# A change to a kernel

A Trainium2 kernel in Tile for eight cores. Each change is traced through the code before it is run; then its result is given, and at the end why.

## The inputs

From the reference program:

~~~python
kernel_name = 'mk_seq_postln_d1_jaxref_r4_790da4'
~~~

The reference program's inputs, by name, type and shape, before any split over the cores:

~~~text
L0_attn_x: bfloat16 [2, 2048, 256]
L0_attn_norm_w: bfloat16 [256]
L0_attn_norm_b: bfloat16 [256]
L0_attn_in_proj_w: bfloat16 [1024, 256]
L0_attn_conv_w: bfloat16 [512, 1, 4]
L0_attn_conv_b: bfloat16 [512]
L0_attn_x_proj_w: bfloat16 [33, 512]
L0_attn_dt_w: bfloat16 [512, 1]
L0_attn_dt_b: bfloat16 [512]
L0_attn_A_log: bfloat16 [512, 16]
L0_attn_D_skip: bfloat16 [512]
L0_attn_out_proj_w: bfloat16 [256, 512]
L0_ffn_router_w: bfloat16 [256, 8]
L0_ffn_router_b: bfloat16 [8]
L0_ffn_w1: bfloat16 [8, 256, 1024]
L0_ffn_b1: bfloat16 [8, 1024]
L0_ffn_w2: bfloat16 [8, 1024, 256]
L0_ffn_b2: bfloat16 [8, 256]
~~~

## The kernel

This version passes the check below.

~~~python
import numpy as np
import ml_dtypes
from concourse import mybir
import concourse.bass as bass
F = mybir.dt.float32
B = mybir.dt.bfloat16
A = mybir.ActivationFunctionType
O = mybir.AluOpType
ALL = [list(range(8))]
NP = 4
T = 128
CAP = 640
EPS = 1e-5
NE = 8
def input_shard_spec():
    return {}
def _consts():
    ident = np.eye(128, dtype=np.float32)
    tri = np.triu(np.ones((128, 128), np.float32))
    red = np.zeros((128, 256), np.float32)
    for dd in range(8):
        red[dd * 16:dd * 16 + 16, 120 + dd] = 1
    ones = np.ones((128, 128), np.float32)
    c = np.concatenate([ident, 2 * ident, tri, ones, red], 1)
    return c.astype(ml_dtypes.bfloat16)
def _percore():
    t = np.zeros((8, 128, 160), np.float32)
    for r in range(8):
        t[r, :, 0] = 1.0 if r > 0 else 0.0
        for q in range(r):
            t[r, q, 32:160] = 1.0
    return t.astype(ml_dtypes.bfloat16)
def kernel(tc, ins, outs):
    nc = tc.nc
    v, s, g, pe = nc.vector, nc.scalar, nc.gpsimd, nc.tensor
    I = {k[3:] if k.startswith("L0_") else k: a[tuple(slice(None) for _ in a.shape)] for k, a in ins.items()}
    pid = nc.sync.partition_id()
    cdram = nc.inline_tensor(_consts(), name="ctab")
    pdram = nc.inline_tensor(_percore(), name="ptab")
    from contextlib import ExitStack
    with ExitStack() as st:
        cp = st.enter_context(tc.sbuf_pool(name="const", bufs=1))
        wk = st.enter_context(tc.sbuf_pool(name="work", bufs=2))
        sc = st.enter_context(tc.sbuf_pool(name="scan", bufs=3))
        pc3 = st.enter_context(tc.sbuf_pool(name="piece", bufs=4))
        tp = st.enter_context(tc.sbuf_pool(name="tmp", bufs=1))
        ps_gen = st.enter_context(tc.psum_pool(name="psg", bufs=4))
        ps_y = st.enter_context(tc.psum_pool(name="psy", bufs=1))
        ps_o = st.enter_context(tc.psum_pool(name="pso", bufs=2))
        ps_a = st.enter_context(tc.psum_pool(name="psa", bufs=1))
        with tc.manual_schedule(engines={mybir.EngineType.Activation, mybir.EngineType.DVE, mybir.EngineType.Pool, mybir.EngineType.PE}):
            _body(tc, nc, I, outs, pid, cdram, pdram, cp, wk, sc, pc3, tp, ps_gen, ps_y, ps_o, ps_a)
def _body(tc, nc, I, outs, pid, cdram, pdram, cp, wk, sc, pc3, tp, ps_gen, ps_y, ps_o, ps_a):
    v, s, g, pe = nc.vector, nc.scalar, nc.gpsimd, nc.tensor
    def setE():
        s.preload_act_table_set("natural_log_exp_and_others")
    def setS():
        s.preload_act_table_set("silu_and_others")
    def setG():
        s.preload_act_table_set("gelu_and_others")
    setE()
    xf = I["attn_x"].flatten_outer_dims()
    xv = xf.rearrange("(p r t) d -> p r t d", p=NP, r=8)
    ct = cp.tile([128, 4 * 128 + 256], B, name="ct")
    ident, ident2, tri, ones = (ct[:, k * 128:(k + 1) * 128] for k in range(4))
    red = ct[:, 512:768]
    x_sb = cp.tile([128, NP, 256], B, name="x_sb")
    xh_sb = [cp.tile([6, 256], B, name=f"xh{j}") for j in range(2)]
    vb = cp.tile([128, 16], B, name="vb")
    cw_b = cp.tile([128, 4, 4], B, name="cw_b")
    pad = cp.tile([128, 1024], B, name="pad")
    al_b = cp.tile([128, 4, 2], B, name="al_b")
    pt = cp.tile([128, 160], B, name="pt")
    rw = cp.tile([128, 2, NE], B, name="rw")
    rb = cp.tile([128, NE], B, name="rb")
    b2 = cp.tile([NE, 256], B, name="b2")
    eps = cp.tile([128, 1], F, name="eps")
    mhalf = cp.tile([128, 1], F, name="mhalf")
    one64 = cp.tile([128, 1], F, name="one64")
    mv = cp.tile([128, NP + 2, 2], F, name="mv")
    rs = cp.tile([128, NP + 2], F, name="rs")
    xwT = cp.tile([128, 4, 128], B, name="xwT")
    wi_n = wk.tile([128, 8, 256], B, name="wi_n", tag="oa", bufs=1)
    xw_n = wk.tile([33, 512], B, name="xw_n", tag="k1", bufs=18)
    wo_n = [wk.tile([128, 4, 128], B, name="wo_n", tag="k1", bufs=18) for _ in range(2)]
    w1 = cp.tile([128, NE, 2, 1024], B, name="w1")
    pre_w = cp.tile([128, 4096], B, name="pre_w", tag="w2_3")
    wiT = pre_w[:, :2048].rearrange("p (k c) -> p k c", k=2)
    diag = pre_w[:, 2048:].rearrange("p (a c) -> p a c", a=16)
    w2 = []
    pmask = pt[:, 0:1]
    ltsel = pt[:8, 32:160]
    v.memset(xwT[:], 0.0)
    v.memset(eps[:], EPS)
    v.memset(mhalf[:], -0.5)
    v.memset(mv[:], 1.0)
    v.memset(one64[:], 0.0)
    v.memset(one64[64:65, :], 1.0)
    v.memset(rb[:], 0.0)
    v.memset(pad[:], 0.0)
    zero = cp.tile([128, 256], B, name="zero")
    v.memset(zero[:], 0.0)
    warm = ps_o.tile([128, 256], F, name="po")
    def warm_up(n, cols):
        for _ in range(n):
            pe.matmul(warm[:, :cols], zero[:, :128], zero[:, :cols], start=True, stop=True)
    warm_up(22, 256)
    wiv = I["attn_in_proj_w"].rearrange("(a p) d -> p a d", p=128)
    nc.scalar.dma_start(ct[:, :128], cdram[:, :128])
    def halo_load(p):
        dst = xh_sb[p // 2][3 * (p % 2):3 * (p % 2) + 3, :]
        if p == 0:
            prev = (pid + 7) % 8
            nc.sync.dma_start(dst, xv[0, bass.ds(prev, 1), 125:128, :].rearrange("o t d -> (o t) d"))
        else:
            nc.sync.dma_start(dst, xf[bass.ds(pid * 128 + (p * 1024 - 3), 3), :])
    nc.sync.dma_start(x_sb[:, 0, :], xv[0, bass.ds(pid, 1), :, :].rearrange("o t d -> t (o d)"))
    halo_load(0)
    halo_load(1)
    nc.sync.dma_start(wi_n[:, :4], wiv[:, :4])
    nc.sync.dma_start(wi_n[:, 4:], wiv[:, 4:])
    nc.sync.dma_start(x_sb[:, 1, :], xv[1, bass.ds(pid, 1), :, :].rearrange("o t d -> t (o d)"))
    nc.sync.dma_start(pt[:], pdram[bass.ds(pid, 1), :, :].rearrange("o p c -> p (o c)"))
    g.dma_start(vb[:, 0:2], I["attn_norm_w"].rearrange("(k p) -> p k", p=128))
    g.dma_start(vb[:, 2:4], I["attn_norm_b"].rearrange("(k p) -> p k", p=128))
    g.dma_start(cw_b[:], I["attn_conv_w"].rearrange("(a p) o k -> p a (o k)", p=128))
    g.dma_start(xw_n[:], I["attn_x_proj_w"])
    g.dma_start(ct[:, 128:], cdram[:, 128:])
    nc.scalar.dma_start(pad[0:1, :512], I["attn_dt_w"].rearrange("c o -> o c"))
    nc.scalar.dma_start(pad[64:65, :512], I["attn_dt_b"].rearrange("(o c) -> o c", o=1))
    nc.scalar.dma_start(pad[0:1, 512:], I["attn_conv_b"].rearrange("(o c) -> o c", o=1))
    nc.scalar.dma_start(vb[:, 4:8], I["attn_D_skip"].rearrange("(k p) -> p k", p=128))
    def load_weights(c, eng):
        e, w = 2 * (c % 4), c // 4
        if w == 0:
            eng.dma_start(w1[:, e:e + 2].rearrange("p e k h -> p (e k) h"),
                          I["ffn_w1"][e:e + 2].rearrange("e (k p) h -> p (e k) h", p=128))
        else:
            t = cp.tile([128, 16, 256], B, name=f"w2_{e // 2}")
            w2.append(t)
            eng.dma_start(t[:], I["ffn_w2"][e:e + 2].rearrange("e (q p) d -> p (e q) d", p=128))
    R = {}
    def fold_load(c, eng):
        if c == 1:
            R[2 * c], R[2 * c + 1] = (sc.tile([128, 1024], B, name="da", bufs=8)[:] for _ in range(2))
        else:
            t = wk.tile([128, 2, 1024], B, name=f"r{c}", tag="oa" if c == 2 else "r3", bufs=1)
            R[2 * c], R[2 * c + 1] = t[:, 0, :], t[:, 1, :]
        if c == 1:
            for e in (2 * c, 2 * c + 1):
                eng.dma_start(R[e], I["ffn_w1"][e, 0:1, :].broadcast_to([128, 1024]))
        else:
            eng.dma_start(t[:], I["ffn_w1"][2 * c:2 * c + 2, 0, :].rearrange("(o e) h -> o e h", o=1).broadcast_to([128, 2, 1024]))
        if c != 1:
            load_weights(c, eng)
    def fold(e, eng=v):
        eng.tensor_tensor(w1[:, e], w1[:, e], R.pop(e)[:, None, :].broadcast_to([128, 2, 1024]), O.subtract)
    def fold_bias(c):
        g.dma_start(w1[0:1, 4 * c:4 * c + 4, 0, :], I["ffn_b1"][4 * c:4 * c + 4, :].rearrange("(o e) h -> o e h", o=1))
    def tr_ps(shape):
        return ps_gen.tile(shape, B, name="g")
    def layer_stats(dst, src, P):
        st6 = wk.tile([P, 6], F, name="st6")
        v.bn_stats(st6[:], src)
        v.bn_aggr(dst, st6[:])
    def rstd(c0, c1):
        s.activation(rs[:, c0:c1], mv[:, c0:c1, 1], A.Ln, bias=eps[:])
        s.activation(rs[:, c0:c1], rs[:, c0:c1], A.Exp, scale=-0.5)
    MC = {0: 0, 1: 2, 2: 3, 3: 4}
    HCOL = (1, 5)
    layer_stats(mv[:, 0, :], x_sb[:, 0, :], 128)
    rstd(0, 1)
    vf = cp.tile([128, 4], F, name="vf")
    xnh = cp.tile([6, 256], B, name="xnh")
    hT = cp.tile([128, 2, NP * 3], B, name="hT")
    nw, nb = vf[:, 0:2], vf[:, 2:4]
    def halo(j):
        v.tensor_scalar(xnh[:], xh_sb[j][:], mv[:6, HCOL[j], 0:1], rs[:6, HCOL[j]:HCOL[j] + 1], O.subtract, O.mult)
        ph = tr_ps([128, 2, 16])
        for k in range(2):
            pe.transpose(ph[:, k, :6], xnh[:, k * 128:(k + 1) * 128], ident[:6, :6])
        yield
        for k in range(2):
            v.tensor_scalar(hT[:, k, 6 * j:6 * j + 6], ph[:, k, :6], nw[:, k:k + 1], nb[:, k:k + 1], O.mult, O.add)
        v.tensor_tensor(hT[:, :, 6 * j:6 * j + 3], hT[:, :, 6 * j:6 * j + 3], pmask[:, :, None].broadcast_to([128, 2, 3]), O.mult)
        yield
    PIECE = [dict() for _ in range(NP)]
    def preA(p):
        d = PIECE[p]
        xn = wk.tile([128, 256], B, name="xn")
        v.tensor_scalar(xn[:], x_sb[:, p, :], mv[:, MC[p], 0:1], rs[:, MC[p]:MC[p] + 1], O.subtract, O.mult)
        pw = tr_ps([128, 2, 128])
        for k in range(2):
            pe.transpose(pw[:, k, :], xn[:, k * 128:(k + 1) * 128], ident)
        if p == 0:
            yield
        xT = wk.tile([128, 2, 131], B, name="xT")
        for k in range(2):
            if p == 1:
                v.tensor_scalar(xT[:, k, 3:131], pw[:, k, :], nw[:, k:k + 1], nb[:, k:k + 1], O.mult, O.add)
            else:
                s.activation(xT[:, k, 3:131], pw[:, k, :], A.Identity, bias=nb[:, k:k + 1], scale=nw[:, k:k + 1])
        if p == 1:
            v.tensor_copy(xT[:, :, 0:3], hT[:, :, 3:6])
        yield
        if p != 1:
            v.tensor_copy(xT[:, :, 0:3], hT[:, :, 3 * p:3 * p + 3])
        xi = wk.tile([128, 4, 131], B, name="xi")
        halves = []
        for a2 in range(2):
            pi = ps_gen.tile([128, 2, 131], F, name="g")
            halves.append(pi)
            for b in range(2):
                a = 2 * a2 + b
                for k in range(2):
                    pe.matmul(pi[:, b], wiT[:, k, a * 128:(a + 1) * 128], xT[:, k], start=(b == 0 and k == 0), stop=(b == 1 and k == 1))
        if p == 0:
            yield
        for a2 in range(2):
            s.activation(xi[:, 2 * a2:2 * a2 + 2], halves[a2][:], A.Copy)
        yield
        def conv():
            d["pcv"] = pcv = ps_gen.tile([128, 4, 128], F, name="g")
            for a in range(4):
                for k in range(4):
                    pe.matmul(pcv[:, a], diag[:, 4 * a + k, :], xi[:, a, k:k + 128], start=(a == 0 and k == 0), stop=False)
                pe.matmul(pcv[:, a], pad[:, 512 + a * 128:512 + (a + 1) * 128], ones, start=False, stop=a == 3)
        def gate():
            d["pz"] = pz = ps_gen.tile([128, 4, 128], F, name="g")
            for a in range(4):
                for k in range(2):
                    pe.matmul(pz[:, a], wiT[:, k, 512 + a * 128:512 + (a + 1) * 128], xT[:, k, 3:131], start=(a == 0 and k == 0), stop=(a == 3 and k == 1))
        def silu_conv():
            d["xc"] = wk.tile([128, 4, 128], B, name="xc", tag="k1", bufs=18)
            s.activation(d["xc"][:], d["pcv"][:], A.Silu)
        def silu_gate():
            d["sz"] = pc3.tile([128, 4, 128], B, name="sz")
            s.activation(d["sz"][:], d["pz"][:], A.Silu)
        def project():
            d["px0"] = px0 = ps_gen.tile([128, 128], F, name="g")
            for a in range(4):
                pe.matmul(px0[:], xwT[:, a, :], d["xc"][:, a], start=a == 0, stop=a == 3)
            d["pb"] = pb = ps_gen.tile([128, 2, 128], F, name="g")
            for w in range(2):
                for a in range(4):
                    pe.matmul(pb[:, w], wx[:, a, w, :], d["xc"][:, a], start=(w == 0 and a == 0), stop=(w == 1 and a == 3))
        def evacuate():
            d["xr"] = wk.tile([128, 128], B, name="xr", bufs=4)
            s.activation(d["xr"][:], d["px0"][:], A.Identity, bias=one64[:])
            d["bc"] = wk.tile([128, 2, 128], B, name="bc", bufs=4)
            s.activation(d["bc"][:], d["pb"][:], A.Copy)
        early = (conv, silu_conv, project, evacuate, gate, silu_gate)
        late = (conv, gate, silu_conv, silu_gate, project, evacuate)
        for step in early if p == 0 else late:
            step()
            yield
    def preB(p):
        d = PIECE[p]
        pv = ps_gen.tile([128, 4, 128], F, name="g")
        for a in range(4):
            pe.matmul(pv[:, a], pad[:, a * 128:(a + 1) * 128], d["xr"][:], start=a == 0, stop=a == 3)
        ex = wk.tile([128, 4, 128], F, name="ex", bufs=2)
        s.activation(ex[:], pv[:], A.Abs)
        s.activation(ex[:], ex[:], A.Exp, scale=-1.0)
        s.activation(ex[:], ex[:], A.Ln, bias=1.0)
        yield
        d["dl"] = dl = wk.tile([128, 4, 128], B, name="dl", tag="k1", bufs=18)
        v.scalar_tensor_tensor(dl[:], pv[:], 0.0, ex[:], O.max, O.add)
        d["dxs"] = dxs = wk.tile([128, 4, 128], B, name="dxs", tag="k1", bufs=18)
        v.tensor_tensor(dxs[:], dl[:], d["xc"][:], O.mult)
        yield
    def skip_term(p, eng=v):
        d = PIECE[p]
        d["xcD"] = pc3.tile([128, 4, 128], B, name="xcD")
        eng.tensor_tensor(d["xcD"][:], d["xc"][:], vb[:, 4:8, None].broadcast_to([128, 4, 128]), O.mult)
    def to_channels(ps):
        shared = []
        for p in ps:
            d = PIECE[p]
            d["bca"] = pc3.tile([128, 8, 2, 128], B, name="bca")
            d["dla"] = pc3.tile([64, 8, 128], B, name="dla")
            d["dxa"] = pc3.tile([64, 8, 128], B, name="dxa")
            shared += [d["bca"][:], d["dla"][:], d["dxa"][:]]
        with tc.collective(replica_groups=ALL, shared_outs=shared, sems=3 * len(ps)) as cc:
            yield
            pat = dict(rearrange="R (S j) a f -> S (a j) R f", sizes={"S": 8, "j": 16})
            got = []
            for n, p in enumerate(ps):
                d = PIECE[p]
                q = cc.sems[3 * n:3 * n + 3]
                i0 = cc.remote_dma_broadcast_einops(d["bca"][:].rearrange("p r q t -> p r (q t)"), d["bc"][:].rearrange("p q t -> p (q t)"),
                                                    remote_sem=q[0], repeat="R p f -> S p R f")
                i1 = cc.remote_dma_broadcast_einops(d["dla"][:], d["dl"][:], remote_sem=q[1], **pat)
                i2 = cc.remote_dma_broadcast_einops(d["dxa"][:], d["dxs"][:], remote_sem=q[2], **pat)
                got += [(q[0], i0, d["bca"]), (q[1], i1, d["dla"]), (q[2], i2, d["dxa"])]
            for sem, inc, t in got:
                cc.wait_inc(sem, inc, acquire=[t[:]])
        yield
    wx = cp.tile([128, 4, 2, 128], B, name="wx")
    An = cp.tile([128, 8], F, name="An")
    woT = cp.tile([128, 4, 256], B, name="woT")
    def prep_in(hh):
        for k in range(2):
            pw = tr_ps([128, 4, 128])
            for a in range(4):
                pe.transpose(pw[:, a, :], wi_n[:, hh * 4 + a, k * 128:(k + 1) * 128], ident)
            if k == 0 or hh == 1:
                v.tensor_scalar(wiT[:, k, hh * 512:(hh + 1) * 512], pw[:].rearrange("p a c -> p (a c)"), 1.0, None, O.mult)
            else:
                s.activation(wiT[:, k, hh * 512:(hh + 1) * 512], pw[:].rearrange("p a c -> p (a c)"), A.Copy)
    def prep_x():
        px = tr_ps([128, 4, 64])
        for a in range(4):
            pe.transpose(px[:, a, :33], xw_n[:, a * 128:(a + 1) * 128], ident[:33, :33])
        v.tensor_copy(xwT[:, :, :33], px[:, :, :33])
        for q in range(2):
            for a in range(4):
                g.tensor_copy(wx[:, a, q, :].rearrange("p (d n) -> p d n", d=8),
                              xwT[:, a, None, 1 + 16 * q:17 + 16 * q].broadcast_to([128, 8, 16]))
    def prep_A():
        s.activation(An[:], al_b[:].rearrange("p a b -> p (a b)"), A.Exp)
        v.tensor_scalar(An[:], An[:], -1.0, None, O.mult)
    def prep_out():
        for b in range(2):
            pw = tr_ps([128, 4, 128])
            for a in range(4):
                pe.transpose(pw[:, a, :], wo_n[b][:, a, :], ident)
            s.activation(woT[:, :, b * 128:(b + 1) * 128], pw[:], A.Copy)
    DA, DX, HL = {}, {}, {}
    def decay(t):
        p, i = divmod(t, 8)
        DA[t] = da = sc.tile([128, 1024], B, name="da", bufs=8)
        nc.sync.dma_start(da[:], PIECE[p]["dla"][8 * i:8 * i + 8].rearrange("p r t -> p (r t)")[:, None].broadcast_to([8, 16, 1024]))
        s.activation(da[:], da[:], A.Exp, scale=An[:, i:i + 1])
    def load_dx(t):
        p, i = divmod(t, 8)
        DX[t] = dx = sc.tile([128, 8, 128], B, name="dx", bufs=6)
        nc.sync.dma_start(dx[:].rearrange("p r t -> p (r t)"),
                          PIECE[p]["dxa"][8 * i:8 * i + 8].rearrange("p r t -> p (r t)")[:, None].broadcast_to([8, 16, 1024]))
    def on_pool(t):
        return t in (3, 4, 5, 6) or (t >= 12)
    def drive(t):
        p, i = divmod(t, 8)
        eng = g if on_pool(t) else v
        eng.tensor_tensor(DX[t][:], DX[t][:], PIECE[p]["bca"][:, :, 0, :], O.mult)
    def scan(t):
        p, i = divmod(t, 8)
        h_ = sc.tile([128, 1024], B, name="h", bufs=2)
        v.tensor_tensor_scan(h_[:], DA.pop(t)[:], DX.pop(t)[:].rearrange("p r t -> p (r t)"), 0.0 if p % 2 == 0 else HL[t - 8][0][:], O.mult, O.add)
        HL[t] = [None, h_]
    def keep(t):
        p, i = divmod(t, 8)
        if p % 2 == 0:
            HL[t][0] = cp.tile([128, 1], F, name=f"hl{p}_{i}")
            v.tensor_copy(HL[t][0][:], HL[t][1][:, 1023:1024])
    HC = {}
    def pool_weighs(t):
        return t >= 8 and t % 8 in (2, 5)
    def weigh(t):
        HC[t] = hc = sc.tile([128, 8, 128], B, name="hc", bufs=4)
        (g if pool_weighs(t) else v).tensor_tensor(hc[:], HL[t][1][:].rearrange("p (r t) -> p r t", r=8), PIECE[t // 8]["bca"][:, :, 1, :], O.mult)
    def reduce(t):
        p, i = divmod(t, 8)
        d = PIECE[p]
        if i == 0:
            d["py"] = ps_y.tile([128, 8, 64], F, name="py")
        hc = HC.pop(t)
        for h in range(2):
            pe.matmul(d["py"][:], red[:, 120 - 8 * i - 64 * h:248 - 8 * i - 64 * h], hc[:, :, 64 * h:64 * h + 64], start=(i == 0 and h == 0), stop=(i == 7 and h == 1))
    cnts = []
    def post(p):
        d = PIECE[p]
        ysb = wk.tile([128, 8, 64], B, name="ysb", bufs=1)
        v.tensor_copy(ysb[:], d["py"][:])
        ya = wk.tile([128, 8, 64], B, name="ya", bufs=1)
        with tc.collective(replica_groups=ALL, shared_outs=[ya[:]], sems=1) as cc:
            (r0,) = cc.sems
            inc = cc.remote_dma_broadcast_einops(
                ya[:], ysb[:], remote_sem=r0, rearrange="R (c j) S t -> S (R j) c t", sizes={"j": 16})
            cc.wait_inc(r0, inc, acquire=[ya[:]])
        yield
        gt = wk.tile([128, 4, 128], B, name="gt", bufs=1)
        halves = lambda t: t[:].rearrange("p a (h t) -> p h a t", h=2)
        v.tensor_tensor(halves(gt), ya[:].rearrange("p (h a) t -> p h a t", h=2), halves(d["xcD"]), O.add)
        v.tensor_tensor(gt[:], gt[:], d["sz"][:], O.mult)
        pa = ps_gen.tile([128, 256], F, name="g")
        for a in range(4):
            pe.matmul(pa[:], gt[:, a, :], woT[:, a, :], start=a == 0, stop=False)
        pe.matmul(pa[:], ident2, x_sb[:, p, :], start=False, stop=True)
        yield
        mvp = wk.tile([128, 2], F, name="mvp")
        layer_stats(mvp[:], pa[:], 128)
        r1 = wk.tile([128, 1], F, name="r1")
        s.activation(r1[:], mvp[:, 1:2], A.Ln, bias=eps[:])
        s.activation(r1[:], r1[:], A.Exp, scale=-0.5)
        yield
        x1 = wk.tile([128, 256], B, name="x1")
        v.tensor_scalar(x1[:], pa[:], mvp[:, 0:1], r1[:], O.subtract, O.mult)
        pw = tr_ps([128, 2, 128])
        for k in range(2):
            pe.transpose(pw[:, k, :], x1[:, k * 128:(k + 1) * 128], ident)
        yield
        x1T = wk.tile([128, 2, 128], B, name="x1T")
        v.tensor_copy(x1T[:], pw[:])
        pl_ = ps_gen.tile([128, NE], F, name="g")
        for k in range(2):
            pe.matmul(pl_[:], x1T[:, k, :], rw[:, k, :], start=k == 0, stop=False)
        pe.matmul(pl_[:], ones, rb[:], start=False, stop=True)
        d.update(x1=x1, x1T=x1T)
        yield
        m8 = wk.tile([128, 8], F, name="m8")
        v.max(m8[:], pl_[:])
        mk = wk.tile([128, NE], B, name="mk")
        v.tensor_scalar(mk[:], pl_[:], m8[:, 1:2], None, O.is_ge)
        nm = wk.tile([128, 1], F, name="nm")
        v.tensor_scalar(nm[:], m8[:, 0:1], -1.0, None, O.mult)
        v.memset(x1T[0:1, 0, :], 1.0)
        sm = wk.tile([128, 1], F, name="sm")
        ge = wk.tile([128, NE], F, name="ge")
        if p < 3:
            s.activation(ge[:], pl_[:], A.Exp, bias=nm[:], accum_out=sm[:])
        else:
            lg = wk.tile([128, NE], F, name="lg")
            v.tensor_copy(lg[:], pl_[:])
        pcn = ps_gen.tile([1, NE], F, name="g")
        pe.matmul(pcn[:], ones[:, 0:1], mk[:], start=True, stop=True)
        yield
        cn = wk.tile([1, NE], B, name="cn")
        v.tensor_copy(cn[:], pcn[:])
        ca = cp.tile([8, NE], B, name=f"ca{p}")
        with tc.collective(replica_groups=ALL, shared_outs=[ca[:]], sems=1) as cc:
            (r0,) = cc.sems
            inc = cc.remote_dma_broadcast_einops(ca[:], cn[:], remote_sem=r0, repeat="R o e -> S (R o) e")
            cc.wait_inc(r0, inc, acquire=[ca[:]])
        cnts.append(ca)
        yield
        pp = ps_gen.tile([128, NE], F, name="g")
        pe.matmul(pp[:], tri, mk[:], start=True, stop=False)
        pe.matmul(pp[:], ltsel, ca[:], start=False, stop=p == 0)
        for q in range(p):
            pe.matmul(pp[:], ones[:8, :], cnts[q][:], start=False, stop=q == p - 1)
        yield
        ok = wk.tile([128, NE], F, name="ok")
        v.scalar_tensor_tensor(ok[:], pp[:], CAP + 0.5, mk[:], O.is_lt, O.mult)
        yield
        if p == 3:
            s.activation(ge[:], lg[:], A.Exp, bias=nm[:], accum_out=sm[:])
        rc = wk.tile([128, 1], F, name="rc")
        v.reciprocal(rc[:], sm[:])
        w = wk.tile([128, NE], F, name="w")
        v.scalar_tensor_tensor(w[:], ge[:], rc[:], ok[:], O.mult, O.mult)
        wb = wk.tile([128, NE], B, name="wb")
        v.tensor_copy(wb[:], w[:])
        d["w"] = w
        yield
        pt_ = ps_gen.tile([NE, 128], F, name="g")
        pe.matmul(pt_[:], wb[:], ident, start=True, stop=True)
        wT = wk.tile([NE, 128], B, name="wT")
        s.activation(wT[:], pt_[:], A.Copy)
        d["wT"] = wT
    def L1(p, e):
        d = PIECE[p]
        hl = []
        for h in range(2):
            phh = ps_gen.tile([128, 4, 128], F, name="g")
            for q in range(4):
                for k in range(2):
                    c = (h * 4 + q) * 128
                    pe.matmul(phh[:, q, :], w1[:, e, k, c:c + 128], d["x1T"][:, k, :], start=(q == 0 and k == 0), stop=(q == 3 and k == 1))
            hs = wk.tile([128, 4, 128], B, name="hs", tag="k1", bufs=18)
            s.activation(hs[:], phh[:], A.Gelu)
            hl.append(hs)
        d["hs", e] = hl
    def L2(p, e):
        d = PIECE[p]
        po = ps_gen.tile([128, 256], F, name="g") if p == 3 and e >= 2 else ps_o.tile([128, 256], F, name="po")
        hl = d.pop(("hs", e))
        for h in range(2):
            for q in range(4):
                pe.matmul(po[:], hl[h][:, q, :], w2[e // 2][:, (e % 2) * 8 + h * 4 + q, :], start=(h == 0 and q == 0), stop=(h == 1 and q == 3))
        d["po", e] = po
    def acc(p, e):
        d = PIECE[p]
        if e == 0:
            d["acc"] = ps_a.tile([128, 256], F, name="acc")
            pe.matmul(d["acc"][:], ident, d["x1"][:], start=True, stop=False)
        d["yw", e] = yw = wk.tile([128, 256], B, name="yw", bufs=3)
        s.activation(yw[:], d.pop(("po", e))[:], A.Copy, scale=d["w"][:, e:e + 1])
    def sum_up(e):
        d = PIECE[3]
        po = d.pop(("po", e))
        if e == 0:
            d["sum"] = wk.tile([128, 256], F, name="sum", bufs=1)
        v.scalar_tensor_tensor(d["sum"][:], po[:], d["w"][:, e:e + 1], (d["x1"] if e == 0 else d["sum"])[:], O.mult, O.add)
    def bias2():
        d = PIECE[3]
        d["acc"] = ps_a.tile([128, 256], F, name="acc")
        pe.matmul(d["acc"][:], d["wT"][:], b2[:], start=True, stop=True)
        v.tensor_tensor(d["sum"][:], d["sum"][:], d["acc"][:], O.add)
        d["acc"] = d["sum"]
    def add(p, e):
        d = PIECE[p]
        pe.matmul(d["acc"][:], ident, d.pop(("yw", e))[:], start=False, stop=False)
        if e == NE - 1:
            pe.matmul(d["acc"][:], d["wT"][:], b2[:], start=False, stop=True)
    def ln2a(p):
        d = PIECE[p]
        d["mv2"] = mv2 = wk.tile([128, 2], F, name="mv2")
        layer_stats(mv2[:], d["acc"][:], 128)
        d["r2"] = r2 = wk.tile([128, 1], F, name="r2")
        if p == 3:
            s.activation(r2[:], mv2[:, 1:2], A.Ln, bias=eps[:])
            s.activation(r2[:], r2[:], A.Exp, scale=-0.5)
        else:
            ve = wk.tile([128, 1], F, name="ve")
            g.tensor_scalar(ve[:], mv2[:, 1:2], EPS, None, O.add)
            g.tensor_tensor(r2[:], ve[:], mhalf[:], O.pow)
            d["mr"] = mr = wk.tile([128, 1], F, name="mr")
            g.tensor_scalar(mr[:], mv2[:, 0:1], -1.0, r2[:], O.mult, O.mult)
    def ln2b(p):
        d = PIECE[p]
        d["ot"] = ot = wk.tile([128, 256], B, name="ot", bufs=4)
        if p == 3:
            v.tensor_scalar(ot[:], d["acc"][:], d["mv2"][:, 0:1], d["r2"][:], O.subtract, O.mult)
        else:
            s.activation(ot[:], d["acc"][:], A.Identity, bias=d["mr"][:], scale=d["r2"][:])
    def ship(p):
        oa = wk.tile([128, 8, 256], B, name="oa", tag="r3" if p % 2 else "oa", bufs=1)
        with tc.collective(replica_groups=ALL, shared_outs=[oa[:]], sems=1) as cc:
            (r0,) = cc.sems
            inc = cc.remote_dma_broadcast_einops(oa[:], PIECE[p]["ot"][:], remote_sem=r0, repeat="R p f -> S p R f")
            cc.wait_inc(r0, inc, acquire=[oa[:]])
        of = outs[0][:, :, :].flatten_outer_dims().rearrange("(p r t) d -> p t r d", p=NP, r=8)
        nc.sync.dma_start(of[p], oa[:])
    nc.sync.dma_start(x_sb[:, 2:, :], xv[2:, bass.ds(pid, 1), :, :].rearrange("p o t d -> t (p o) d"))
    fold_load(0, nc.sync)
    halo_load(2)
    halo_load(3)
    al = I["attn_A_log"].rearrange("(a s b d) n -> s (d n) a b", a=4, s=8, b=2)
    for b in range(2):
        nc.sync.dma_start(al_b[:, :, b], al[bass.ds(pid, 1), :, :, b].rearrange("o p a -> p (o a)"))
    fold_load(1, nc.sync)
    v.tensor_copy(vf[:], vb[:, 0:4])
    A0, A1, A2, A3 = (preA(p) for p in range(NP))
    H0, H1 = halo(0), halo(1)
    X0, X1, X2 = to_channels([0]), to_channels([1]), to_channels([2, 3])
    next(X0)
    g.tensor_tensor(diag, ident[:, None, :].broadcast_to([128, 16, 128]),
                    cw_b[:].rearrange("p a k -> p (a k)")[:, :, None].broadcast_to([128, 16, 128]), O.mult)
    next(A0)
    warm_up(20, 128)
    layer_stats(mv[:6, 1, :], xh_sb[0][:], 6)
    rstd(1, 2)
    next(A0)
    prep_in(0)
    next(H0)
    next(H0)
    warm_up(6, 128)
    next(A0)
    layer_stats(mv[:, 2, :], x_sb[:, 1, :], 128)
    rstd(2, 3)
    next(A0)
    prep_x()
    setS()
    next(A0)
    next(A1)
    prep_in(1)
    next(A0)
    setE()
    PB = [preB(p) for p in range(NP)]
    next(A0)
    skip_term(0)
    for q in (2, 3):
        layer_stats(mv[:, MC[q], :], x_sb[:, q, :], 128)
    layer_stats(mv[:6, 5, :], xh_sb[1][:], 6)
    next(A0)
    next(PB[0])
    next(A1)
    next(PB[0])
    rstd(3, 6)
    prep_A()
    setS()
    next(X0)
    next(A0)
    next(A1)
    next(A1)
    next(A0)
    next(A1)
    next(A1)
    setE()
    fold(0)
    next(A1)
    next(A1)
    fold(1)
    def late_loads():
        for b in range(2):
            g.dma_start(wo_n[b][:], I["attn_out_proj_w"][b * 128:(b + 1) * 128, :].rearrange("p (a c) -> p a c", a=4))
        g.dma_start(rw[:], I["ffn_router_w"].rearrange("(k p) e -> p k e", p=128))
        g.dma_start(rb[0:1, :], I["ffn_router_b"].rearrange("(o e) -> o e", o=1))
        g.dma_start(b2[:], I["ffn_b2"])
    for t in range(3):
        decay(t)
        load_dx(t)
        if t == 1:
            load_weights(1, nc.scalar)
    drive(0)
    sched = {}
    def at(k, fn, *a):
        sched.setdefault(k, []).append((fn, a))
    at(0, fold_load, 2, nc.scalar)
    at(2, fold_load, 3, nc.scalar)
    at(1, late_loads)
    at(0, next, H1)
    at(0, next, A2)
    at(0, decay, 3)
    at(0, load_dx, 3)
    at(0, next, A3)
    at(3, fold, 2)
    at(3, fold, 3)
    at(1, next, H1)
    at(1, next, A2)
    at(1, decay, 4)
    at(1, load_dx, 4)
    at(1, next, A3)
    at(2, decay, 5)
    at(2, load_dx, 5)
    for A_ in (A2, A3):
        at(2, next, A_)
        at(2, next, A_)
    at(3, setS)
    for A_ in (A2, A3):
        at(3, next, A_)
        at(3, next, A_)
    at(3, setE)
    at(4, decay, 6)
    at(4, next, A2)
    at(4, next, A2)
    at(4, next, A3)
    at(4, next, A3)
    at(5, decay, 7)
    at(4, fold, 4, g)
    at(6, skip_term, 1, g)
    at(6, fold, 5, g)
    at(6, next, PB[1])
    at(6, next, PB[2])
    at(6, next, PB[3])
    at(8, next, PB[1])
    at(8, next, X1)
    at(8, next, X1)
    at(9, next, PB[2])
    at(9, next, PB[3])
    at(9, next, X2)
    at(9, next, X2)
    at(9, fold, 6, g)
    at(9, fold, 7, g)
    at(10, skip_term, 2, g)
    at(10, skip_term, 3, g)
    at(4, fold_bias, 0)
    at(11, fold_bias, 1)
    for j, k in enumerate((12, 18, 22, 26)):
        at(k, load_weights, 4 + j, nc.scalar)
    at(12, prep_out)
    for j in range(4):
        at(9, decay, 8 + j)
        at(15, decay, 12 + j)
    for q in range(NP):
        k0 = 16 * (q + 1)
        P = post(q)
        for o in (0, 3, 4, 5, 6, 7, 8, 12, 14, 14, 15):
            if q < 3:
                at(k0 + o, next, P, None)
    for q in range(3):
        k0 = 16 * (q + 1)
        if q < 2:
            for j in range(2):
                at(k0 + 6, decay, 8 * (q + 2) + j)
        at(k0 + 7, setG)
        for e in range(8):
            at(k0 + 7 + e, L1, q, e)
            if q < 2:
                at(k0 + 16 + e, L2, q, e)
                at(k0 + 17 + e, acc, q, e)
                at(k0 + 18 + e, add, q, e)
        at(k0 + 14, setE)
        if q < 2:
            for j, k in zip(range(2, 8), (15, 16, 17, 18, 20, 21)):
                at(k0 + k, decay, 8 * (q + 2) + j)
        if q < 2:
            at(k0 + 27, ln2a, q)
            at(k0 + 30, ln2b, q)
    def finish():
        p3 = lambda: next(P, None)
        p3()
        L2(2, 0)
        L2(2, 1)
        acc(2, 0)
        acc(2, 1)
        p3()
        ship(0)
        L2(2, 2)
        add(2, 0)
        L2(2, 3)
        acc(2, 2)
        add(2, 1)
        p3()
        setG()
        L2(2, 4)
        acc(2, 3)
        add(2, 2)
        p3()
        L2(2, 5)
        acc(2, 4)
        add(2, 3)
        p3()
        ship(1)
        L2(2, 6)
        acc(2, 5)
        add(2, 4)
        p3()
        L1(3, 0)
        L2(2, 7)
        acc(2, 6)
        add(2, 5)
        p3()
        L1(3, 1)
        acc(2, 7)
        add(2, 6)
        L1(3, 2)
        add(2, 7)
        L1(3, 3)
        L1(3, 4)
        p3()
        p3()
        for e in range(5, 8):
            L1(3, e)
        setE()
        L2(3, 0)
        L2(3, 1)
        p3()
        ln2a(2)
        sum_up(0)
        L2(3, 2)
        sum_up(1)
        ln2b(2)
        ship(2)
        L2(3, 3)
        sum_up(2)
        p3()
        for e in range(4, 8):
            L2(3, e)
            sum_up(e - 1)
            if e == 5:
                bias2()
        sum_up(7)
        ln2a(3)
        ln2b(3)
        ship(3)
    def run(k):
        for fn, a in sched.pop(k, ()):
            fn(*a)
    for t in range(32):
        last = t % 8 == 7
        if last:
            weigh(t - 1)
        scan(t)
        if t > 0:
            keep(t - 1)
        if pool_weighs(t):
            weigh(t)
        if last:
            reduce(t - 2)
            reduce(t - 1)
        run(2 * t)
        if last:
            weigh(t)
            reduce(t)
        else:
            if t % 8 >= 2 and not pool_weighs(t - 2):
                reduce(t - 2)
            if t % 8 >= 3 and pool_weighs(t - 3):
                reduce(t - 3)
            if t % 8 != 0 and not pool_weighs(t - 1):
                weigh(t - 1)
        if t + 1 < 32 and not on_pool(t + 1):
            drive(t + 1)
        lead = 3 if t < 8 else 4
        for u in ((12,) if t == 8 else (t + lead,)):
            if u < 32 and on_pool(u):
                drive(u)
        for u in ((8, 9, 10) if t == 4 else (t + 6,)):
            if u < 32 and t not in (2, 3):
                load_dx(u)
        run(2 * t + 1)
    for k in sorted(sched):
        run(k)
    finish()
~~~

## The check

Each version is built for the chip and then run in the instruction-level simulator with its race detector on. The run must end, and the outputs must be finite and agree with the reference within bounds. A version can fail by a data race, a semaphore race, a deadlock, NaN or inf, wrong values, a read of memory that it has not written, or a refusal by the build. The simulator fills memory that was never written with NaN and refuses most reads of bytes that still belong to an earlier tile. Tile gives a tile its slot at its first write; tiles of one tag take their slots in the order in which the code first writes them, while other ready work may be reordered; a deadlock over slots is found when the kernel is built.

## Change 1, to the kernel above

~~~diff
--- before.py
+++ after.py
@@ -194,7 +194,7 @@
             pe.transpose(pw[:, k, :], xn[:, k * 128:(k + 1) * 128], ident)
         if p == 0:
             yield
-        xT = wk.tile([128, 2, 131], B, name="xT")
+        xT = wk.tile([128, 2, 131], B, name="xT", bufs=4)
         for k in range(2):
             if p == 1:
                 v.tensor_scalar(xT[:, k, 3:131], pw[:, k, :], nw[:, k:k + 1], nb[:, k:k + 1], O.mult, O.add)
@@ -249,9 +249,7 @@
             s.activation(d["xr"][:], d["px0"][:], A.Identity, bias=one64[:])
             d["bc"] = wk.tile([128, 2, 128], B, name="bc", bufs=4)
             s.activation(d["bc"][:], d["pb"][:], A.Copy)
-        early = (conv, silu_conv, project, evacuate, gate, silu_gate)
-        late = (conv, gate, silu_conv, silu_gate, project, evacuate)
-        for step in early if p == 0 else late:
+        for step in (conv, silu_conv, project, evacuate, gate, silu_gate):
             step()
             yield
     def preB(p):
@@ -579,18 +577,8 @@
     next(PB[0])
     rstd(3, 6)
     prep_A()
-    setS()
     next(X0)
-    next(A0)
-    next(A1)
-    next(A1)
-    next(A0)
-    next(A1)
-    next(A1)
-    setE()
     fold(0)
-    next(A1)
-    next(A1)
     fold(1)
     def late_loads():
         for b in range(2):
@@ -624,19 +612,20 @@
     at(1, next, A3)
     at(2, decay, 5)
     at(2, load_dx, 5)
-    for A_ in (A2, A3):
-        at(2, next, A_)
-        at(2, next, A_)
+    at(2, next, A1)
+    at(2, next, A2)
+    at(2, next, A3)
     at(3, setS)
-    for A_ in (A2, A3):
+    for A_ in (A1, A2, A3):
+        at(3, next, A_)
+    for A_ in (A0, A1, A2, A3):
+        if A_ is not A0:
+            at(3, next, A_)
+            at(3, next, A_)
         at(3, next, A_)
         at(3, next, A_)
     at(3, setE)
     at(4, decay, 6)
-    at(4, next, A2)
-    at(4, next, A2)
-    at(4, next, A3)
-    at(4, next, A3)
     at(5, decay, 7)
     at(4, fold, 4, g)
     at(6, skip_term, 1, g)
@@ -644,15 +633,15 @@
     at(6, next, PB[1])
     at(6, next, PB[2])
     at(6, next, PB[3])
-    at(8, next, PB[1])
-    at(8, next, X1)
-    at(8, next, X1)
-    at(9, next, PB[2])
-    at(9, next, PB[3])
-    at(9, next, X2)
-    at(9, next, X2)
-    at(9, fold, 6, g)
-    at(9, fold, 7, g)
+    at(9, next, PB[1])
+    at(9, next, X1)
+    at(9, next, X1)
+    at(10, next, PB[2])
+    at(10, next, PB[3])
+    at(10, next, X2)
+    at(10, next, X2)
+    at(10, fold, 6, g)
+    at(10, fold, 7, g)
     at(10, skip_term, 2, g)
     at(10, skip_term, 3, g)
     at(4, fold_bias, 0)
@@ -787,8 +776,8 @@
         for u in ((12,) if t == 8 else (t + lead,)):
             if u < 32 and on_pool(u):
                 drive(u)
-        for u in ((8, 9, 10) if t == 4 else (t + 6,)):
-            if u < 32 and t not in (2, 3):
+        for u in ((8, 9, 10, 11) if t == 5 else (t + 6,)):
+            if u < 32 and t not in (2, 3, 4):
                 load_dx(u)
         run(2 * t + 1)
     for k in sorted(sched):
~~~

### Trace

1. The diff, hunk by hunk.
 - `xT` goes from 2 slots to 4.
 - Every piece takes the step order conv, silu_conv, project, evacuate, gate, silu_gate.
 - The startup loses setS/setE, two `next(A0)` and six `next(A1)`.
 - Slots 2 to 4 of `sched` are rewritten: conv of pieces 1 to 3 at 2; silu_conv, project, evacuate, gate and silu_gate at 3, with piece 0's gate.
 - PB[1] and X1 move from 8 to 9; PB[2], PB[3], X2 and folds 6 and 7 move from 9 to 10.
 - `load_dx` of 8, 9 and 10 moves from t=4 to t=5, together with 11.

2. Generator counts. Piece 0 has ten yields: transposes, xT, pi, xi, then six steps. The startup calls `next(A0)` eight times, ending at evacuate, and at(3) adds two, for gate and silu_gate. Piece 1 has eight: two at startup (xT, xi), conv at 2, silu_conv at 3, then four more at 3. Pieces 2 and 3 have one each at 0, 1 and 2, then five at 3. In the at(3) loop `if A_ is not A0` supplies project and evacuate to pieces 1 to 3. No StopIteration and no missed step.

3. Names before use. PB[0] reads `xr` and `xc` of piece 0, made by the eight startup calls. The second `next(X0)` needs `bc`, `dl` and `dxs` of 0, all ready. `skip_term(1, g)` and PB[1..3] at 6 follow at(3). `sz` is first read in `post`, at 16 or later. Closed.

4. xT lifetime. xT0 is read by `gate` at 3, while xT1, xT2 and xT3 are already written (xT2 and xT3 at 0). Four tiles are live, and four slots hold them. Two would have blocked; `bufs=4` closes it.

5. xi has only two slots. xi0 is released by conv 0 at startup. xi1 is now read by conv 1 at 2, yet xi2 and xi3 are written at 1. xi2 takes xi0's slot; xi3 needs xi1's. ScalarE therefore stops in `s.activation(xi[:, 2 * a2:2 * a2 + 2], halves[a2][:], A.Copy)` of piece 3 until TensorE runs conv 1. Can TensorE get there? Ahead of conv 1 stand piece 3's pi matmuls, which need xT3 (ScalarE, at 0) and the halo copy (VectorE, at 1, after H1's second next). None needs the blocked copy.

6. PSUM in that window. Tag `g` has four banks: pi2a, pi2b, pi3a, pi3b. pcv1 needs pi2a, whose reader is piece 2's copy, ahead of the stalled copy on ScalarE. So conv 1 runs, releases xi1, and piece 3's copies proceed. pcv2 takes pi2b; pcv3 takes pi3a after its copy. No cycle. No reduce stands between, since `t % 8 >= 2` fails at t=1. The stall is a forward wait, not a deadlock.

7. Slot 3 on PSUM. pcv1, pcv2 and pcv3 are held; silu_conv frees them in order. pz0 takes the fourth bank, then px0 and pb of piece 1 take pcv1's and pcv2's banks. Each later tile waits for an earlier ScalarE read already issued ahead of it. `xr` and `bc` have four slots each. Closed.

8. `ex` has two slots, and PB[1], PB[2] and PB[3] write it at 6. PB[0]'s tile has been released by its `dl`. The third new tile waits for PB[1]'s `dl`, now at 9 instead of 8. Does VectorE need ScalarE between? It runs scan(4), keep(3), run(8), weigh(3), then dl 1. DA[4] was issued at 1, and decay(6) and decay(7) at 4 and 5, all before 6. The three pv tiles hold three banks, and no other `g` tile is requested before 9. No cycle.

9. Activation tables. The startup stays in the exp set after the earlier setE, so `rstd`, `prep_A` and the first decays are served. At 3 the silu set covers Silu, with Copy and Identity between; ScalarE's skill page calls such cheap functions filler in every set. decay(5) at 2 precedes setS and decay(6) at 4 follows setE.

10. X1 and the readers. At 9 the list order is PB[1], X1, X1, then decay 8 to 11, which were appended later. `PIECE[1]["dla"]` exists by then. X2 opens and closes at 10, after X1 closed; decays 16 and up come after that. `load_dx(8..11)` at t=5 runs after run(10). At t=4 the guard `t not in (2, 3, 4)` skips u=10; t=6 goes on with 12. Each of 8 to 31 is loaded once.

11. dx slots. Write order is 0, 1, 2, 3, 6, 4, 5, 7, 8, 9, 10, 11. With six slots, tile 11 needs the release of tile 5, and scan(5) comes before the load in t=5. drive(8) at t=7 follows the load. Closed. Tag `da`: decay(11) is the fourteenth tile and needs the sixth, da 3, consumed at scan(3).

12. Folds 6 and 7 at 10 still precede `fold_bias(1)` at 11, so the bias row is written after the subtraction. Piece 3's gate reads `wiT` at 3; `w2_3` is loaded at 26. Tag k1 has 1+3+2+3+6 = 15 tiles before `hs`, under 18.

13. Space, with each slot padded to 32 bytes. const: 80288 (w1 32768, w2 32768, the rest 14752). scan: 16384+12288+4096+8192 = 40960. piece: 4096+4096+16384+8192+8192 = 40960. work: oa, r3 and k1 26624; xn 1024; xT 4×544 = 2176; xi 2112; xr 1024; bc 2048; ex 4096; ysb, ya and gt 3072; x1 and x1T 2048; wT 512; yw 1536; sum 1024; ot 2048; small ones 1152; in all 50496. Total 212704. The Trainium skill's SBUF page gives about 208 KiB usable, 212992. It fits narrowly, with 1088 bytes more in use than before. Any further constants the builder places are not printed, so this is close but not shown to overflow.

14. Weighing. Values are unchanged, since the same matmuls and activations run on the same data. The riskiest access is xi3's write into xi1's slot; conv 1, which needs nothing behind that write, closes it. The residual risk is the space margin, then a builder that dislikes the forward wait. The forecast is a pass.

Verdict before the run: it passes the check (chance of passing: 77 in 100).

### Result

The version passed the check.

## Why change 1 passed

A near version deadlocked:

~~~text
concourse.bass_interp.DeadlockException: Deadlock detected!
Tile g_645 (needed by I-646, InstMatmult from kernel.py::242) is waiting for a slot of tag 'g' (without tag= or offset=, a tile's tag is its name) of pool 'psg' (bufs=4); all of that tag's slots are held by g_613, g_618, g_629, g_634.
If the tiles on a line above must be live at the same time, raise bufs= for their tag or give some of them another tag.
Core 0, ins I-647, InstMatmult from kernel.py::242 deadlocked waiting for instruction I-646, InstMatmult from kernel.py::242 to start in instruction I-647
[cut]
~~~

From that version to this one:

~~~diff
--- before.py
+++ after.py
@@ -579,5 +579,4 @@
     prep_A()
     next(X0)
-    next(A1)
     fold(0)
     fold(1)
@@ -614,4 +613,5 @@
     at(2, decay, 5)
     at(2, load_dx, 5)
+    at(2, next, A1)
     at(2, next, A2)
     at(2, next, A3)
@@ -619,7 +619,7 @@
     for A_ in (A1, A2, A3):
         at(3, next, A_)
-        at(3, next, A_)
     for A_ in (A0, A1, A2, A3):
         if A_ is not A0:
+            at(3, next, A_)
             at(3, next, A_)
         at(3, next, A_)
~~~

The place most likely to break is slot 3, where pieces 1 to 3 draw tiles from the four `psg` banks of tag `g`. The rule comes from the message and the code: a tile waits until one of its tag's slots is free, so the read that frees it must not stand behind work that needs the waiting tile.

The near version put two `next` calls per piece in the first loop over A1, A2, A3, so TensorE's order had `project` of all three pieces before it reached anything that follows an `evacuate`. Pieces 1 and 2 then hold `px0` and `pb`, four banks. The message agrees: by the hunk headers line 242 is `pe.matmul(px0[:], xwT[:, a, :], d["xc"][:, a], start=a == 0, stop=a == 3)`, so g_645 is a `px0`. The names g_613, g_618, g_629, g_634 and g_645 lie 5, 11, 5 and 11 apart. That is a `px0` with its four matmuls, then a `pb` with its eight and the next piece's `xc` with its Silu, twice over, so the held tiles are `px0` and `pb` of pieces 1 and 2 and the waiting one is piece 3's `px0`. Piece 1's `evacuate` would free two banks, but on ScalarE it follows piece 0's `silu_gate`. That needs `pz0`, whose matmuls follow piece 3's `project` on TensorE. The cycle closes.

In this version the first loop makes one call, `silu_conv`. Piece 0's gate and its read come next. Then each piece runs project, evacuate, gate and silu_gate before the next begins, so at most four banks are in use and each waited-for ScalarE read is already ahead. Moving `next(A1)` to slot 2 only shifts the conv.

The trace in hindsight. The forecast was right. Step 7 decided it: it follows `g` through slot 3 and finds that each later tile waits for a ScalarE read "already issued ahead of it". No step's conclusion is false. Step 8's list of VectorE's work between slots 6 and 9 leaves out `weigh(2)`, which runs after `run(6)`; it reads only `scan(2)`'s output and `bca`, so it needs nothing from ScalarE. The recount agrees: eight `next(A0)` calls at startup, 15 tiles of k1, and 212704 bytes against about 208 KiB. Step 14 names xi3's slot as the riskiest access, whereas the near version's run shows that the margin lay in the order of project and evacuate. The pass settles the space doubt of step 13 and the forward wait of steps 5 and 6 for the build and simulator; no chip run is shown.

To carry over. When a change regroups the steps of several pieces that share one PSUM tag, count the banks held before the first freeing read, and check that on its engine this read does not stand behind one that needs a later tile.
